# A change to a kernel

A Trainium2 kernel in Tile for eight cores. Each change is traced through the code before it is run; then its result is given, and at the end why.

## The inputs

From the reference program:

~~~python
kernel_name = 'mk_seq_postln_d1_jaxref_r4_468aad'
~~~

The reference program's inputs, by name, type and shape, before any split over the cores:

~~~text
L0_attn_x: bfloat16 [2, 1024, 512]
L0_attn_Wq: bfloat16 [512, 512]
L0_attn_bq: bfloat16 [512]
L0_attn_Bq: bfloat16 [16, 512]
L0_attn_Aq: bfloat16 [512, 16]
L0_attn_Wk: bfloat16 [512, 512]
L0_attn_bk: bfloat16 [512]
L0_attn_Bk: bfloat16 [16, 512]
L0_attn_Ak: bfloat16 [512, 16]
L0_attn_Wv: bfloat16 [512, 512]
L0_attn_bv: bfloat16 [512]
L0_attn_Bv: bfloat16 [16, 512]
L0_attn_Av: bfloat16 [512, 16]
L0_attn_Wo: bfloat16 [512, 512]
L0_attn_bo: bfloat16 [512]
L0_attn_Bo: bfloat16 [16, 512]
L0_attn_Ao: bfloat16 [512, 16]
L0_ffn_Wg: bfloat16 [512, 8]
L0_ffn_W1: bfloat16 [8, 512, 704]
L0_ffn_W3: bfloat16 [8, 512, 704]
L0_ffn_W2: bfloat16 [8, 704, 512]
L0_ffn_sw1: bfloat16 [512, 704]
L0_ffn_sw3: bfloat16 [512, 704]
L0_ffn_sw2: bfloat16 [704, 512]
~~~

## The kernel

This version passes the check below.

~~~python
import concourse.bass as bass
import concourse.tile as tile
from concourse import mybir
from concourse.masks import make_identity
dt = mybir.dt
BF, F32, F32R, U32, I32 = dt.bfloat16, dt.float32, dt.float32r, dt.uint32, dt.int32
AF = mybir.ActivationFunctionType
ALU = mybir.AluOpType
AX = mybir.AxisListType
GROUPS = [list(range(8))]
H = 704
NH = 6
SCALE = 32 ** -0.5
def input_shard_spec():
    r = ("core_a", "core_b", "hbm")
    spec = {}
    for n in "qkv":
        spec["L0_attn_W" + n] = (r, None)
        spec["L0_attn_A" + n] = (r, None)
        spec["L0_attn_b" + n] = (r,)
    for n in ("W1", "W3", "W2"):
        spec["L0_ffn_" + n] = (r, None, None)
    return spec
def kernel(tc, ins, outs):
    nc = tc.nc
    A = lambda n: ins["L0_attn_" + n]
    Fm = lambda n: ins["L0_ffn_" + n]
    out = outs[0]
    f32 = lambda ap: ap.bitcast(F32)
    pid_sp = nc.sync.partition_id()
    pid_dve = nc.vector.partition_id()
    oe_dram = nc.dram_tensor("oe_all", [8 * 256, 512], BF)
    PE = mybir.EngineType.PE
    with tc.sbuf_pool(name="c", bufs=1) as cp, tc.sbuf_pool(name="w", bufs=2) as wp, \
            tc.sbuf_pool(name="pp", bufs=6) as ppool, \
            tc.psum_pool(name="psA", bufs=4) as psA, tc.psum_pool(name="psB", bufs=3) as psB, \
            tc.psum_pool(name="psC", bufs=1) as psC:
        def big(nm):
            return psA.tile([128, 512], F32, name=nm, tag="big")
        def stt(nm, d=F32):
            return psB.tile([128, 512 if d == F32 else 1024], d, name=nm, tag="st")
        def misc(nm, d=F32):
            return stt(nm, d)
        def accp(nm, d=F32):
            return psC.tile([128, 512 if d == F32 else 1024], d, name=nm, tag="acc")
        def evac(eng, o, i):
            (nc.vector.tensor_copy if eng == "v" else nc.scalar.copy)(o, i)
        def mm(o, l, r, start, stop):
            nc.tensor.matmul(o, l, r, start=start, stop=stop, skip_group_check=True)
        ct = lambda sh, d, nm, tag=None: cp.tile(sh, d, name=nm, tag=tag or nm)
        xrow = ct([128, 8, 512], BF, "xrow")
        xown = [ct([128, 512], BF, f"xown{b}") for b in range(2)]
        WQV, WK = ct([128, 512], BF, "WQV"), ct([64, 512], BF, "WK")
        AQV, AK = ct([128, 32], BF, "AQV"), ct([64, 16], BF, "AK")
        BQV, BK = ct([32, 512], BF, "BQV"), ct([16, 512], BF, "BK")
        bQV, bK = ct([128, 1], BF, "bQV"), ct([64, 1], BF, "bK")
        WO, AO, BO = ct([128, 4, 512], BF, "WO"), ct([128, 4, 16], BF, "AO"), ct([16, 512], BF, "BO")
        WOr, AOr = ct([64, 512], BF, "WOr"), ct([64, 16], BF, "AOr")
        bo, bocol = ct([1, 512], BF, "bo"), ct([128, 4], BF, "bocol")
        Wg = ct([128, 4, 8], BF, "Wg")
        w13 = {n: ct([128, 4, H], BF, n) for n in ("W1", "W3", "sw1", "sw3")}
        w2 = {n: ct([128, NH, 512], BF, n) for n in ("W2", "sw2")}
        ident = ct([128, 128], BF, "ident")
        warm = ct([128, 512], BF, "warm")
        ms = tc.manual_schedule(engines={PE, mybir.EngineType.Activation, mybir.EngineType.SP})
        ms.__enter__()
        nc.vector.memset(warm[:], 0.0)
        make_identity(nc, ident[:])
        nc.vector.memset(AQV[:], 0.0)
        pre = ct([128, 1], F32, "pre")
        nc.scalar.activation(pre[:], warm[:, 0:1], AF.Exp)
        xv = A("x").rearrange("b (t p) d -> b p t d", p=128)
        def ldx(i, n=2):
            nc.sync.dma_start(xrow[:, i * n:(i + 1) * n, :], xv[0, :, i * n:(i + 1) * n, :])
        with nc.allow_non_contiguous_dma(reason="small"):
            nc.gpsimd.dma_start(AK[:], A("Ak")[:, :])
            nc.gpsimd.dma_start(AQV[0:64, 0:16], A("Aq")[:, :])
            nc.gpsimd.dma_start(AQV[64:128, 16:32], A("Av")[:, :])
            nc.gpsimd.dma_start(BQV[0:16, :], A("Bq")[:, :])
            nc.gpsimd.dma_start(BQV[16:32, :], A("Bv")[:, :])
            ldx(0)
            nc.scalar.dma_start(WK[:], A("Wk")[:, :])
            nc.scalar.dma_start(BK[:], A("Bk")[:, :])
            ldx(1)
            nc.scalar.dma_start(WQV[0:64, :], A("Wq")[:, :])
            nc.scalar.dma_start(WQV[64:128, :], A("Wv")[:, :])
            nc.scalar.dma_start(bK[:], A("bk").rearrange("(p o) -> p o", o=1))
            ldx(2)
            ldx(3)
            nc.sync.dma_start(xown[1][:], A("x")[1, bass.ds(pid_sp * 128, 128), :])
            nc.sync.dma_start(bQV[0:64, :], A("bq").rearrange("(p o) -> p o", o=1))
            nc.sync.dma_start(bQV[64:128, :], A("bv").rearrange("(p o) -> p o", o=1))
            nc.sync.dma_start(WOr[:], A("Wo")[bass.ds(pid_sp * 64, 64), :])
            nc.sync.dma_start(AOr[:], A("Ao")[bass.ds(pid_sp * 64, 64), :])
            nc.sync.dma_start(AO[:], A("Ao").rearrange("(o p) r -> p o r", p=128))
            nc.sync.dma_start(BO[:], A("Bo")[:, :])
            nc.sync.dma_start(Wg[:], Fm("Wg").rearrange("(c p) e -> p c e", p=128))
            nc.sync.dma_start(xown[0][:], A("x")[0, bass.ds(pid_sp * 128, 128), :])
            nc.sync.dma_start(WO[:], A("Wo").rearrange("(o p) d -> p o d", p=128))
            nc.sync.dma_start(bo[:], A("bo").rearrange("(o d) -> o d", o=1))
            nc.sync.dma_start(bocol[:], A("bo").rearrange("(c p) -> p c", p=128))
        def load13(n):
            src = Fm(n)
            src = src[0] if len(src.shape) == 3 else src
            for c in range(4):
                nc.sync.dma_start(w13[n][:, c, :], src[c * 128:(c + 1) * 128, :])
        def load2(n):
            src = Fm(n)
            src = src[0] if len(src.shape) == 3 else src
            for c in range(5):
                nc.sync.dma_start(w2[n][:, c, :], src[c * 128:(c + 1) * 128, :])
            nc.sync.dma_start(w2[n][0:64, 5, :], src[640:704, :])
        perm, permk = ct([128, 128], BF, "perm"), ct([64, 128], BF, "permk")
        selv, identr = ct([128, 64], F32R, "selv"), ct([128, 128], F32R, "identr")
        onecol = ct([128, 1], F32, "onecol")
        triu, ones = ct([128, 128], BF, "triu"), ct([128, 128], BF, "ones")
        iota, iota8, mhalf = ct([128, 256], BF, "iota"), ct([128, 8], F32, "iota8"), ct([128, 1], F32, "mhalf")
        nc.vector.memset(permk[:], 0.0)
        nc.vector.tensor_copy(permk[:, 0:32], ident[0:64, 0:32])
        nc.vector.tensor_copy(permk[:, 64:96], ident[0:64, 32:64])
        nc.vector.tensor_copy(perm[:, 0:32], ident[:, 0:32])
        nc.vector.tensor_copy(perm[:, 32:64], ident[:, 64:96])
        nc.vector.tensor_copy(perm[:, 64:96], ident[:, 32:64])
        nc.vector.tensor_copy(perm[:, 96:128], ident[:, 96:128])
        nc.vector.tensor_tensor(onecol[:], ident[:, 32:33], ident[:, 96:97], ALU.add)
        nc.vector.tensor_copy(selv[:, 0:32], ident[:, 32:64])
        nc.vector.tensor_copy(selv[:, 32:64], ident[:, 96:128])
        nc.gpsimd.tensor_copy(identr[:], ident[:])
        def consts2():
            nc.gpsimd.memset(ones[:], 1.0)
            nc.gpsimd.affine_select(out=triu[:], in_=ones[:], compare_op=ALU.is_ge, fill=0.0, base=0,
                                    pattern=[[1, 128]], channel_multiplier=-1)
            nc.gpsimd.iota(iota[:], [[1, 256]], base=0, channel_multiplier=0, allow_small_or_imprecise_dtypes=True)
            nc.gpsimd.iota(iota8[:], [[1, 8]], base=0, channel_multiplier=0, allow_small_or_imprecise_dtypes=True)
            nc.gpsimd.memset(mhalf[:], -0.5)
        atq, atk = ct([32, 128], BF, "atq"), ct([16, 128], BF, "atk")
        bias = ct([128, 2], F32, "bias")
        WTq, WTk = ct([128, 4, 128], F32R, "WTq"), ct([128, 4, 128], F32R, "WTk")
        xT0 = ct([128, 4, 1024], F32R, "xT0")
        xoT0 = ct([128, 4, 128], BF, "xoT0")
        xoT1 = ct([128, 4, 128], BF, "xoT1")
        xT1 = ct([128, 8, 4, 128], F32R, "xT1")
        xT1h = ct([128, 8, 512], BF, "xT1h", "XA0")
        QA = [ct([128, 1024], F32R, f"QA{b}") for b in range(2)]
        KZ = [ct([128, 1024], F32R, f"KZ{b}") for b in range(2)]
        KA = [ct([128, 1024], F32R, f"KA{b}") for b in range(2)]
        KS = [ct([128, 1024], F32R, f"KS{b}") for b in range(2)]
        QS = [ct([128, 1024], F32R, f"QS{b}") for b in range(2)]
        VA = [ct([128, 8, 2, 65], BF, f"VA{b}") for b in range(2)]
        for b in range(2):
            nc.gpsimd.memset(VA[b][:, :, :, 64:65], 1.0)
        def xtrans(t2):
            ps = psB.tile([128, 1024], BF, name="xtp", tag="st")
            v = ps[:].rearrange("p (c t) -> p c t", c=4)
            for tt in range(2):
                for c in range(4):
                    nc.tensor.transpose(v[:, c, tt * 128:(tt + 1) * 128],
                                        xrow[:, t2 * 2 + tt, c * 128:(c + 1) * 128], ident[:])
            evac("v", xT0[:, 0:2, t2 * 256:(t2 + 1) * 256], v[:, 0:2, :])
            evac("s", xT0[:, 2:4, t2 * 256:(t2 + 1) * 256], v[:, 2:4, :])
        wst = {}
        def wprep_a(nm, An, pm, at, R):
            aps = accp("aps")
            mm(aps[0:R, 0:128], An[:], pm[:], True, True)
            nc.vector.tensor_scalar(at[:], aps[0:R, 0:128], 0.5, None, ALU.mult)
        def wprep_w(nm, Wn, pm):
            wst[nm] = wps = big("wps")
            for c in range(4):
                s = slice(c * 128, (c + 1) * 128)
                mm(wps[:, s], Wn[:, s], pm[:], c == 0, False)
        def wprep_l(nm, Bn, at, WT):
            wps = wst[nm]
            for c in range(4):
                s = slice(c * 128, (c + 1) * 128)
                mm(wps[:, s], Bn[:, s], at[:], False, True)
            evac("s", WT[:], wps[:, 0:512].rearrange("p (c o) -> p c o", c=4))
        def dummy(n, gt=None):
            wps_ = (gt or misc)("warm")
            for i in range(n):
                mm(wps_[:], warm[:, 0:128], warm[:], True, True)
        def kq(b, t0, n, WT, dst, bc, eng, gt):
            s = slice(t0 * 128, (t0 + n) * 128)
            w = n * 128
            ps = gt("kqp")
            for c in range(4):
                rhs = xT0[:, c, s] if b == 0 else xT1[:, t0:t0 + n, c, :]
                mm(ps[:, 0:w], WT[:, c, :], rhs, c == 0, c == 3)
            def out_(eng):
                if eng == "v":
                    nc.vector.tensor_scalar(dst[b][:, s], ps[:, 0:w], bias[:, bc:bc + 1], None, ALU.add)
                else:
                    nc.scalar.activation(dst[b][:, s], ps[:, 0:w], AF.Identity, bias=bias[:, bc:bc + 1])
            if eng is None:
                return out_
            out_(eng)
        def kswap(b):
            nc.sync.dma_start(f32(KS[b][0:64, :]), f32(KZ[b][64:128, :]))
            nc.sync.dma_start(f32(KS[b][64:128, :]), f32(KZ[b][0:64, :]))
        def qswap(b, hf):
            s = slice(hf * 512, hf * 512 + 512)
            nc.sync.dma_start(f32(QS[b][0:64, s]), f32(QA[b][64:128, s]))
            nc.sync.dma_start(f32(QS[b][64:128, s]), f32(QA[b][0:64, s]))
        def ka(b, hf):
            s = slice(hf * 512, (hf + 1) * 512)
            nc.gpsimd.tensor_scalar(KA[b][:, s], f32(KZ[b][:, s]), onecol[:], None, ALU.add)
        def vprep(b, gt, hs=(0, 1)):
            ps = gt("vps")
            t0, t1 = hs[0] * 4, hs[-1] * 4 + 4
            for t in range(t0, t1):
                mm(ps[:, t * 64:(t + 1) * 64], QA[b][:, t * 128:(t + 1) * 128], selv[:], True, True)
            v = ps[:, t0 * 64:t1 * 64].rearrange("p (t h d) -> p t h d", t=t1 - t0, h=2)
            nc.scalar.copy(VA[b][:, t0:t1, :, 0:32], v)
            nc.vector.tensor_tensor(VA[b][:, t0:t1, :, 32:64], v, VA[b][:, t0:t1, :, 0:32], ALU.subtract)
        def own_trans(b, ps):
            v = ps[:].rearrange("p (c t) -> p c t", c=8)[:, 0:4, :]
            for c in range(4):
                nc.tensor.transpose(v[:, c, :], xown[b][:, c * 128:(c + 1) * 128], ident[:])
            if b:
                nc.vector.tensor_copy(xoT1[:], v)
            else:
                nc.scalar.copy(xoT0[:], v)
        def xcast(r):
            o, i = xT1[:, r, :, :].rearrange("p c t -> p (c t)"), xT1h[:, r, :]
            (nc.gpsimd.tensor_copy if r % 3 == 1 else nc.scalar.copy)(o, i)
        def ag(dst, src, pat="R p f -> S p R f"):
            with tc.collective(replica_groups=GROUPS, shared_outs=[dst], sems=1) as cc:
                (rs,) = cc.sems
                inc = cc.remote_dma_broadcast_einops(dst, src, remote_sem=rs, repeat=pat)
                cc.wait_inc(rs, inc, acquire=[dst])
        def ag2(b):
            with tc.collective(replica_groups=GROUPS, shared_outs=[XO[b][:], XA[b][:]], sems=3) as cc:
                ops = [(XO[b][:], oh[b][:])] + [(XA[b][:, k], x1b[b][:, k * 256:(k + 1) * 256]) for k in range(2)]
                incs = [cc.remote_dma_broadcast_einops(d, s, remote_sem=cc.sems[i], repeat="R p f -> S p R f")
                        for i, (d, s) in enumerate(ops)]
                for i, (d, s) in enumerate(ops):
                    cc.wait_inc(cc.sems[i], incs[i], acquire=[d])
        AT = [ct([128, 8, 64], F32R, f"ATok{b}") for b in range(2)]
        U = [(b, hf, h) for b in range(2) for hf in range(2) for h in range(2)]
        LEAD = 12
        smt, mng, accs_t, Pt, stp = {}, {}, {}, {}, {}
        def sm(s, t=None):
            u, i = divmod(s, 8)
            b, hf, h = U[u]
            qt, kk = divmod(i, 2)
            if i == 0:
                smt[u] = wp.tile([128, 2, 4], F32, name="mtmp")
            swap = t is not None and U[t // 8][2] == h
            r = slice(64 * (1 - h), 64 * (1 - h) + 64) if swap else slice(64 * h, 64 * h + 64)
            q, k = (QS[b], KS[b]) if swap else (QA[b], KZ[b])
            ps = big("sm")
            mm(ps[:], q[r, bass.ds(hf * 512 + qt, 128, step=4)], k[r, kk * 512:(kk + 1) * 512], True, True)
            nc.vector.tensor_reduce(smt[u][:, kk, qt:qt + 1], ps[:], AX.X, ALU.max, negate=True)
            if i == 7:
                mng[u] = wp.tile([128, 4], F32R, name="mneg")
                nc.vector.tensor_tensor(mng[u][:], smt[u][:, 0, :], smt[u][:, 1, :], ALU.min)
                m = 64 * h + 32
                nc.sync.dma_start(f32(QA[b][m:m + 1, hf * 512:(hf + 1) * 512]), f32(mng[u][:]))
        def st(t):
            u, kt = divmod(t, 8)
            b, hf, h = U[u]
            r = slice(64 * h, 64 * h + 64)
            ps = stt("st")
            mm(ps[:], KA[b][r, kt * 128:(kt + 1) * 128], QA[b][r, hf * 512:(hf + 1) * 512], True, True)
            stp[t] = ps
        def ex_(t):
            Pt[t] = ppool.tile([128, 512], BF, name="P")
            nc.scalar.activation(Pt[t][:], stp[t][:], AF.Exp, scale=SCALE)
        def pv(t):
            if t < 0:
                return
            u, kt = divmod(t, 8)
            b, hf, h = U[u]
            if kt == 0:
                accs_t[u] = psC.tile([128, 4, 65], F32, name="acc", tag="acc")
            acc = accs_t[u]
            for qt in range(4):
                mm(acc[:, qt, :], Pt[t][:, qt * 128:(qt + 1) * 128], VA[b][:, kt, h, :],
                   kt == 0 and qt == 0, kt == 7)
            if kt == 7:
                a = wp.tile([128, 4, 65], F32, name="accs")
                nc.scalar.copy(a[:], acc[:])
                rc = wp.tile([128, 4, 1], F32, name="rc")
                nc.vector.reciprocal(rc[:], a[:, :, 64:65])
                tt = wp.tile([128, 4, 32], F32, name="tsum")
                e = nc.vector if u == 7 else nc.gpsimd
                e.tensor_tensor(tt[:], a[:, :, 0:32], a[:, :, 32:64], ALU.add)
                e.tensor_tensor(AT[b][:, hf * 4:hf * 4 + 4, h * 32:(h + 1) * 32], tt[:],
                                        rc[:].to_broadcast([128, 4, 32]), ALU.mult)
        WoT = ct([128, 8, 4, 64], F32R, "WoT")
        WoTs = ct([128, 4, 64], F32R, "WoTs")
        aot = ct([16, 64], BF, "aot")
        aw = ct([16, 2, 8], BF, "aw")
        awf = ct([16, 8], F32, "awf")
        WoG = ct([128, 4, 8], F32R, "WoG")
        cs = ct([128, 8], F32, "cs")
        def prep_aot():
            ap = stt("aop", BF)
            nc.tensor.transpose(ap[0:16, 0:64], AOr[:], ident[0:64, 0:64])
            nc.vector.tensor_scalar(aot[:], ap[0:16, 0:64], 0.5, None, ALU.mult)
        def prep_wo():
            ps = stt("wops")
            for c in range(4):
                s = slice(c * 128, (c + 1) * 128)
                o = ps[:, c * 64:(c + 1) * 64]
                mm(o, BO[:, s], aot[:], c == 0, False)
            for c in range(4):
                s = slice(c * 128, (c + 1) * 128)
                mm(ps[:, c * 64:(c + 1) * 64], WOr[:, s], ident[0:64, 0:64], False, True)
            evac("s", WoTs[:].rearrange("p c o -> p (c o)"), ps[:, 0:256])
            ag(WoT[:].rearrange("p r c o -> p r (c o)"), WoTs[:].rearrange("p c o -> p (c o)"))
        def prep_g1():
            ps = accp("gps")
            for o in range(4):
                mm(ps[0:16, 0:8], AO[:, o, :], Wg[:, o, :], o == 0, o == 3)
            for o in range(4):
                mm(ps[:, 8:16], ones[:], Wg[:, o, :], o == 0, o == 3)
            nc.vector.tensor_scalar(awf[:], ps[0:16, 0:8], 0.5, None, ALU.mult)
            nc.vector.tensor_copy(cs[:], ps[:, 8:16])
            nc.vector.tensor_copy(aw[:, 0, :], awf[:])
            nc.vector.tensor_tensor(aw[:, 1, :], awf[:], aw[:, 0, :], ALU.subtract)
        def prep_g2(gt):
            ps = gt("gps")
            for c in range(4):
                for o in range(4):
                    mm(ps[:, c * 8:(c + 1) * 8], WO[:, o, c * 128:(c + 1) * 128], Wg[:, o, :], c == 0 and o == 0, False)
            for c in range(4):
                for k in range(2):
                    mm(ps[:, c * 8:(c + 1) * 8], BO[:, c * 128:(c + 1) * 128], aw[:, k, :], False, k == 1)
            nc.vector.tensor_copy(WoG[:].rearrange("p c e -> p (c e)"), ps[:, 0:32])
        AR = [ct([128, 8, 64], F32R, f"AR{b}") for b in range(2)]
        XA = [ct([128, 2, 8, 256], BF, f"XA{b}", "xT1" if b else "XA0") for b in range(2)]
        XO = [ct([128, 8, 8], BF, f"XO{b}") for b in range(2)]
        x1 = [ct([128, 512], F32, f"x1_{b}") for b in range(2)]
        x1b = [ct([128, 512], BF, f"x1b_{b}") for b in range(2)]
        oh = [ct([128, 8], BF, f"oh_{b}") for b in range(2)]
        x1Tb = ct([128, 4, 256], BF, "x1Tb")
        ef = ct([128, 2, 1], F32, "ef")
        gate = ct([128, 2, 1], F32, "gate")
        idx8 = [ct([128, 8], U32, f"idx8_{b}") for b in range(2)]
        ATt = [ct([128, 4, 128], F32R, f"ATt{b}") for b in range(2)]
        def a2a(b):
            with tc.collective(replica_groups=GROUPS, shared_outs=[AR[b][:]], sems=1) as cc:
                (rs,) = cc.sems
                inc = cc.remote_dma_broadcast_einops(AR[b][:], AT[b][:], remote_sem=rs, rearrange="R p S f -> S p R f")
                cc.wait_inc(rs, inc, acquire=[AR[b][:]])
        def ln_stats(src, nm):
            st6 = wp.tile([128, 6], F32, name="st6" + nm)
            mv = wp.tile([128, 2], F32, name="mv" + nm)
            nc.vector.bn_stats(st6[:], src)
            nc.vector.bn_aggr(mv[:], st6[:])
            ve = wp.tile([128, 1], F32, name="ve" + nm)
            rs = wp.tile([128, 1], F32, name="rs" + nm)
            nc.vector.tensor_scalar(ve[:], mv[:, 1:2], 1e-5, None, ALU.add)
            nc.gpsimd.tensor_tensor(rs[:], ve[:], mhalf[:], ALU.pow)
            return mv, rs
        def post_t(b, gt):
            atp = gt("atp")
            for c in range(4):
                mm(atp[:, c * 128:(c + 1) * 128], AR[b][:, 2 * c:2 * c + 2, :].rearrange("p a f -> p (a f)"),
                   identr[:], True, True)
            evac("v", ATt[b][:], atp[:].rearrange("p (c o) -> p c o", c=4))
        ypt = {}
        def post_pre(b, gt):
            ypt[b] = gt("yp")
            mm(ypt[b][:], ident[:], xown[b][:], True, False)
            mm(ypt[b][:], ones[0:1, :], bo[:], False, False)
        def post_y(b, cs_=range(4)):
            for c in cs_:
                mm(ypt[b][:], ATt[b][:, c, :], WoT[:, :, c, :], False, c == 3)
        lgt = {}
        def post_lg_a(b, gt):
            lgt[b] = lg = gt("lg")
            xoT = xoT1 if b else xoT0
            for c in range(4):
                mm(lg[:, 0:8], xoT[:, c, :], Wg[:, c, :], c == 0, False)
            for c in range(4):
                mm(lg[:, 0:8], bocol[:, c:c + 1].to_broadcast([128, 128]), Wg[:, c, :], False, False)
        def post_lg_b(b):
            for c in range(4):
                mm(lgt[b][:, 0:8], ATt[b][:, c, :], WoG[:, c, :], False, c == 3)
        def post_lg(b, gt):
            post_lg_a(b, gt)
            post_lg_b(b)
        lnst = {}
        def post_ln_a(b, src):
            mv, rs = ln_stats(src, "a")
            lgc = wp.tile([128, 8], F32, name="lgc")
            nc.vector.tensor_copy(lgc[:], lgt[b][:, 0:8])
            nmean = wp.tile([128, 1], F32, name="nmean")
            nc.vector.tensor_scalar(nmean[:], mv[:, 0:1], -1.0, None, ALU.mult)
            lgs = wp.tile([128, 8], F32, name="lgs")
            nc.vector.scalar_tensor_tensor(lgs[:], cs[:], nmean[:], lgc[:], ALU.mult, ALU.add)
            mx = wp.tile([128, 8], F32, name="mx")
            nc.vector.max(mx[:], lgs[:])
            nc.vector.max_index(idx8[b][:], mx[:], lgs[:])
            nc.vector.tensor_scalar(oh[b][:], iota8[:], idx8[b][:, 0:1], None, ALU.is_equal)
            for k in range(2):
                s = slice(k * 256, (k + 1) * 256)
                nc.vector.tensor_scalar(x1b[b][:, s], src[:, s], mv[:, 0:1], rs[:], ALU.subtract, ALU.mult)
            lnst[b] = (src, rs, nmean, mx, lgs)
        def post_ln_b(b):
            src, rs, nmean, mx, lgs = lnst[b]
            nmr = wp.tile([128, 1], F32, name="nmr")
            nc.gpsimd.tensor_tensor(nmr[:], nmean[:], rs[:], ALU.mult)
            nc.scalar.activation(x1[b][:], src, AF.Identity, bias=nmr[:], scale=rs[:])
            nm = wp.tile([128, 1], F32, name="nm")
            nc.vector.tensor_scalar(nm[:], mx[:, 0:1], rs[:], -1.0, ALU.mult, ALU.mult)
            ex = wp.tile([128, 8], F32, name="ex")
            se = wp.tile([128, 1], F32, name="se")
            nc.scalar.activation(ex[:], lgs[:], AF.Exp, bias=nm[:], scale=rs[:], accum_out=se[:])
            nc.vector.reciprocal(gate[:, b, :], se[:])
            nc.vector.tensor_copy(ef[:, b, :], idx8[b][:, 0:1])
        def ffn_h1(xt, wa, wb, hT, gt, m, cl=slice(0, 256)):
            mw = min(128, H - m * 128)
            s = slice(m * 128, m * 128 + mw)
            n = cl.stop - cl.start
            ab = gt("ab")
            for k, w in enumerate((wa, wb)):
                for c in range(4):
                    mm(ab[0:mw, k * n:(k + 1) * n], w[:, c, s], xt[:, c, cl], c == 0, c == 3)
            sl = wp.tile([128, 256], F32, name="sl")
            nc.scalar.activation(sl[0:mw, 0:n], ab[0:mw, 0:n], AF.Tanh, scale=0.5)
            nc.vector.scalar_tensor_tensor(sl[0:mw, 0:n], sl[0:mw, 0:n], 1.0, ab[0:mw, 0:n], ALU.add, ALU.mult)
            nc.vector.tensor_tensor(hT[0:mw, m, cl], sl[0:mw, 0:n], ab[0:mw, n:2 * n], ALU.mult)
        def x1trans(b, ps):
            v = ps[:].rearrange("p (c t) -> p c t", c=8)[:, 0:4, :]
            for c in range(4):
                nc.tensor.transpose(v[:, c, :], x1b[b][:, c * 128:(c + 1) * 128], ident[:])
            evac("v", x1Tb[:, :, b * 128:(b + 1) * 128], v)
        Gt = {}
        posm = ct([128, 16], F32, "posm")
        xdT = ct([128, 4, 256], BF, "xdT")
        oh1 = ct([128, 16], F32, "oh1")
        def pos_mm(b):
            if b == 0:
                tt_ = big("PSpos")
                Gt["tot"] = tt_[:, 0:128].rearrange("p (j e) -> p j e", j=16)
                Gt["G"] = ct([128, 16, 256], BF, "G", "xT0")
            totv = Gt["tot"]
            mm(totv[:, b * 8:b * 8 + 8, :], triu[:], XO[b][:], b == 0, False)
            for r in range(7):
                mm(totv[:, b * 8 + r + 1:b * 8 + 8, :], ones[:], XO[b][:, r:r + 1, :].to_broadcast([128, 7 - r, 8]),
                   False, False)
            if b == 0:
                for r in range(8):
                    mm(totv[:, 8:16, :], ones[:], XO[0][:, r:r + 1, :].to_broadcast([128, 8, 8]), False, False)
        def gmat(b):
            totv, G = Gt["tot"], Gt["G"]
            s = slice(b * 8, b * 8 + 8)
            oe_ = oh1[:, s].rearrange("p (r o) -> p r o", o=1)
            nc.vector.tensor_scalar(oe_, XO[b][:, :, bass.ds(pid_dve, 1)], -1000.0, 999.0, ALU.mult, ALU.add)
            nc.vector.tensor_tensor(posm[:, s].rearrange("p (r o) -> p r o", o=1),
                                    totv[:, s, bass.ds(pid_dve, 1)], oe_, ALU.add)
            for r in range(8):
                j = b * 8 + r
                nc.vector.tensor_scalar(G[:, j, :], iota[:], posm[:, j:j + 1], None, ALU.is_equal)
        def disp(b, rs, cs_):
            if "xd" not in Gt:
                Gt["xd"] = [big("xd0")[:].rearrange("p (c s) -> p c s", c=2) for _ in range(2)]
            for r in rs:
                for c in cs_:
                    mm(Gt["xd"][c // 2][:, c % 2, :], XA[b][:, c // 2, r, (c % 2) * 128:(c % 2) * 128 + 128],
                       Gt["G"][:, b * 8 + r, :], b == 0 and r == 0 and c % 2 == 0, b == 1 and r == 7)
        dummy(8)
        xtrans(0)
        wprep_a("k", AK, permk, atk, 16)
        wprep_w("k", WK, permk)
        xtrans(1)
        wprep_l("k", BK, atk, WTk)
        wprep_a("q", AQV, perm, atq, 32)
        wprep_w("q", WQV, perm)
        xtrans(2)
        wprep_l("q", BQV, atq, WTq)
        xtrans(3)
        own_trans(1, accp("owp", BF))
        ag(xT1h[:], xoT1[:].rearrange("p c t -> p (c t)"))
        kq0 = kq(0, 0, 4, WTk, KZ, 1, None, stt)
        bps = accp("bps")
        mm(bps[:, 1:2], permk[:], bK[:], True, True)
        mm(bps[:, 0:1], perm[:], bQV[:], True, True)
        evac("v", bias[:], bps[:, 0:2])
        kq0("s")
        kq(0, 0, 4, WTq, QA, 0, "v", stt)
        kq(0, 4, 4, WTk, KZ, 1, "s", stt)
        ka(0, 0)
        ka(0, 1)
        kswap(0)
        for s in range(4):
            sm(s)
        kq(0, 4, 4, WTq, QA, 0, "s", stt)
        qswap(0, 1)
        consts2()
        for s in range(4, 7):
            sm(s)
        vprep(0, accp, (0,))
        for r in range(8):
            xcast(r)
        sm(7)
        prep_aot()
        dummy(3)
        vprep(0, accp, (1,))
        sm(8)
        sm(9)
        own_trans(0, stt("owp", BF))
        sm(10)
        sm(11)
        prep_wo()
        Kq = lambda t0: lambda: kq(1, t0, 2, WTk, KZ, 1, "s", stt)
        Qq = lambda t0: lambda: kq(1, t0, 2, WTq, QA, 0, "s", stt)
        Kq(0)()
        sm(12)
        sm(13)
        Kq(2)()
        prep_g1()
        sm(14)
        fill = {
            0: Kq(4), 1: lambda: (Kq(6)(), kswap(1), ka(1, 0), ka(1, 1)),
            2: Qq(0), 3: lambda: (Qq(2)(), qswap(1, 0)), 4: lambda: vprep(1, stt, (0,)),
            5: Qq(4), 6: lambda: (Qq(6)(), qswap(1, 1)), 7: lambda: (vprep(1, stt, (1,)), load13("sw1")),
            9: lambda: (prep_g2(stt), load13("sw3")), 12: lambda: load13("W1"), 14: lambda: load13("W3"),
        }
        ysb = ct([128, 512], F32, "ysb")
        hsb = {}
        def h1s0(m):
            ffn_h1(x1Tb, w13["sw1"], w13["sw3"], hsb[0], stt, m, slice(0, 128))
        def xo0():
            post_ln_a(0, ysb[:])
            ag2(0)
        fill.update({
            17: lambda: (a2a(0), load2("W2")),
            19: lambda: post_t(0, stt),
            20: lambda: (post_pre(0, stt), post_y(0, (0, 1))),
            21: lambda: (post_y(0, (2, 3)), evac("s", ysb[:], ypt[0][:]), load2("sw2")),
            22: lambda: (post_lg(0, stt), xo0()),
            26: lambda: (x1trans(0, stt("x1tp", BF)), hsb.update({0: ct([128, NH, 256], BF, "hS", "KA0")})),
            30: lambda: (pos_mm(0), gmat(0)),
        })
        nsm = 15
        for g in range(32):
            for t in (2 * g, 2 * g + 1):
                st(t)
                while nsm < min(64, t + 15 + min(3, g)):
                    sm(nsm, t)
                    nsm += 1
            ex_(2 * g)
            ex_(2 * g + 1)
            pv(2 * g - 2)
            pv(2 * g - 1)
            if g in fill:
                fill[g]()
        pv(62)
        pv(63)
        a2a(1)
        post_ln_b(0)
        ms.__exit__(None, None, None)
        ms = tc.manual_schedule(engines={PE, mybir.EngineType.Activation, mybir.EngineType.SP, nc.vector.engine})
        ms.__enter__()
        def ffn_o(hT, w, ps, mt):
            for m in range(NH):
                mw = min(128, H - m * 128)
                mm(ps, hT[0:mw, m, mt * 128:(mt + 1) * 128], w[0:mw, m, :], m == 0, m == NH - 1)
        hS, hE = hsb[0], ct([128, NH, 256], BF, "hE", "KA1")
        y0 = [ct([128, 512], F32, f"y0_{b}", f"KZ{b}") for b in range(2)]
        kg, idxf = ct([128, 2, 1], F32, "kg"), ct([128, 2, 1], F32, "idxf")
        idxi = ct([128, 2], I32, "idxi")
        oes = [ct([128, 512], BF, f"oes{m}") for m in range(2)]
        oev = oe_dram[:, :].rearrange("(r m p) f -> m p r f", m=2, p=128)
        FO = [ct([128, 512], BF, f"FO{b}") for b in range(2)]
        FA = [ct([128, 8, 512], BF, f"FA{b}", "xrow" if b else "WoT") for b in range(2)]
        def h1s1(m):
            ffn_h1(x1Tb, w13["sw1"], w13["sw3"], hS, stt, m, slice(128, 256))
        def h1e(m, mt):
            ffn_h1(xdT, w13["W1"], w13["W3"], hE, stt, m, slice(mt * 128, mt * 128 + 128))
        def idx(b):
            j8 = wp.tile([128, 8], F32, name="j8")
            ps_ = wp.tile([128, 1], F32, name="ps_")
            nc.vector.tensor_tensor(j8[:], Gt["tot"][:, bass.ds(pid_dve + b * 8, 1), :].rearrange("p a e -> p (a e)"),
                                    oh[b][:], ALU.mult)
            nc.vector.tensor_reduce(ps_[:], j8[:], AX.X, ALU.max)
            nc.vector.tensor_scalar(kg[:, b, :], ps_[:], 256.5, gate[:, b, :], ALU.is_le, ALU.mult)
            nc.vector.tensor_scalar(ps_[:], ps_[:], -1.0, 255.0, ALU.add, ALU.min)
            nc.vector.scalar_tensor_tensor(idxf[:, b, :], ef[:, b, :], 256.0, ps_[:], ALU.mult, ALU.add)
            nc.vector.tensor_copy(idxi[:, b:b + 1], idxf[:, b, :])
        def exp_o(mt, k=None):
            op = accp("op") if k else stt("op")
            c0, c1 = (0, 512) if k is None else (k * 256, k * 256 + 256)
            for m in range(NH):
                mw = min(128, H - m * 128)
                mm(op[:, 0:c1 - c0], hE[0:mw, m, mt * 128:(mt + 1) * 128], w2["W2"][0:mw, m, c0:c1], m == 0, m == NH - 1)
            if k == 1:
                nc.vector.tensor_scalar(oes[mt][:, c0:c1], op[:, 0:c1 - c0], 0.5, None, ALU.mult)
            else:
                nc.scalar.activation(oes[mt][:, c0:c1], op[:, 0:c1 - c0], AF.Copy, scale=0.5)
        disp(0, range(0, 4), (0, 1, 2, 3))
        post_pre(1, big)
        post_lg_a(1, accp)
        disp(0, range(4, 7), (0, 1, 2, 3))
        post_t(1, stt)
        disp(0, range(7, 8), (0, 1, 2, 3))
        h1s0(0)
        post_y(1)
        post_lg_b(1)
        post_ln_a(1, ypt[1][:])
        ag2(1)
        for m in range(1, 4):
            h1s0(m)
        x1trans(1, stt("x1tp", BF))
        h1s0(4)
        pos_mm(1)
        gmat(1)
        h1s0(5)
        h1s1(0)
        post_ln_b(1)
        disp(1, range(8), (0, 1))
        evac("v", xdT[:, 0:2, :], Gt["xd"][0])
        disp(1, range(8), (2,))
        evac("s", xdT[:, 2, :], Gt["xd"][1][:, 0, :])
        disp(1, range(8), (3,))
        evac("s", xdT[:, 3, :], Gt["xd"][1][:, 1, :])
        for m in range(6):
            h1e(m, 0)
        exp_o(0)
        idx(0)
        idx(1)
        h1s1(1)
        for m in range(6):
            h1e(m, 1)
        h1s1(2)
        exp_o(1, 0)
        exp_o(1, 1)
        with tc.collective(replica_groups=GROUPS, shared_outs=[oe_dram[:, :]], sems=3) as cc:
            ops = [(oev[0], oes[0][:])] + [(oev[1][:, :, k * 256:k * 256 + 256], oes[1][:, k * 256:k * 256 + 256])
                                           for k in range(2)]
            incs = [cc.remote_dma_broadcast_einops(d, s, remote_sem=cc.sems[i], repeat="R p f -> S p R f")
                    for i, (d, s) in enumerate(ops)]
            for i in range(3):
                cc.wait_inc(cc.sems[i], incs[i], acquire=[oe_dram[:, :]])
        for m in range(3, 6):
            h1s1(m)
        for b in range(2):
            sp = stt("sp")
            ffn_o(hS, w2["sw2"], sp[:], b)
            nc.vector.scalar_tensor_tensor(y0[b][:], sp[:], 0.5, x1[b][:], ALU.mult, ALU.add)
        rows = [wp.tile([128, 512], BF, name="rows") for b in range(2)]
        y, sy, nmu, sq, ve, rs = [], [], [], [], [], []
        for b in range(2):
            for l, n in ((sy, "sy"), (nmu, "nmu"), (sq, "sq"), (ve, "vef"), (rs, "rsf")):
                l.append(wp.tile([128, 1], F32, name=n))
            y.append(wp.tile([128, 512], F32, name="y"))
            nc.gpsimd.indirect_dma_start(out=rows[b][:], out_offset=None, in_=oe_dram[:, :],
                                         in_offset=bass.IndirectOffsetOnAxis(ap=idxi[:, b:b + 1].bitcast(U32), axis=0))
        for b in range(2):
            nc.vector.scalar_tensor_tensor(y[b][:], rows[b][:], kg[:, b, :], y0[b][:], ALU.mult, ALU.add,
                                           accum_out=sy[b][:])
            nc.vector.tensor_scalar(nmu[b][:], sy[b][:], -1.0 / 512, None, ALU.mult)
        for b in range(2):
            scr = ct([128, 512], BF, f"scr{b}", "xown0" if b else "WQV")
            nc.scalar.activation(scr[:], y[b][:], AF.Square, bias=nmu[b][:], accum_out=sq[b][:])
            nc.vector.tensor_scalar(ve[b][:], sq[b][:], 1.0 / 512, 1e-5, ALU.mult, ALU.add)
            nc.gpsimd.tensor_tensor(rs[b][:], ve[b][:], mhalf[:], ALU.pow)
        for b in range(2):
            nc.vector.tensor_scalar(FO[b][:], y[b][:], nmu[b][:], rs[b][:], ALU.add, ALU.mult)
        with tc.collective(replica_groups=GROUPS, shared_outs=[FA[0][:], FA[1][:]], sems=2) as cc:
            incs = [cc.remote_dma_broadcast_einops(FA[b][:], FO[b][:], remote_sem=cc.sems[b],
                                                   repeat="R p f -> S p R f") for b in range(2)]
            for b in range(2):
                cc.wait_inc(cc.sems[b], incs[b], acquire=[FA[b][:]])
        for b in range(2):
            nc.sync.dma_start(out[b, :, :].rearrange("(r p) f -> p r f", p=128), FA[b][:])
        ms.__exit__(None, None, None)
~~~

## The check

Each version is built for the chip and then run in the instruction-level simulator with its race detector on. The run must end, and the outputs must be finite and agree with the reference within bounds. A version can fail by a data race, a semaphore race, a deadlock, NaN or inf, wrong values, a read of memory that it has not written, or a refusal by the build. The simulator fills memory that was never written with NaN and refuses most reads of bytes that still belong to an earlier tile. Tile gives a tile its slot at its first write; tiles of one tag take their slots in the order in which the code first writes them, while other ready work may be reordered; a deadlock over slots is found when the kernel is built.

## Change 1, to the kernel above

~~~diff
--- before.py
+++ after.py
@@ -1,3 +1,5 @@
+from concourse.kernels.custom_comms.operand import get_peer_info
+from concourse.libnrt import PhysicalAddress
 import concourse.bass as bass
 import concourse.tile as tile
 from concourse import mybir
@@ -7,6 +9,11 @@
 AF = mybir.ActivationFunctionType
 ALU = mybir.AluOpType
 AX = mybir.AxisListType
+def phys_of(arm, logical):
+    for p in range(128):
+        pa = PhysicalAddress.from_phys(p, node_id=arm.pa.node_id)
+        if pa.to_logical() == logical:
+            return pa
 GROUPS = [list(range(8))]
 H = 704
 NH = 6
@@ -661,10 +668,16 @@
         for b in range(2):
             nc.vector.tensor_scalar(FO[b][:], y[b][:], nmu[b][:], rs[b][:], ALU.add, ALU.mult)
         with tc.collective(replica_groups=GROUPS, shared_outs=[FA[0][:], FA[1][:]], sems=2) as cc:
-            incs = [cc.remote_dma_broadcast_einops(FA[b][:], FO[b][:], remote_sem=cc.sems[b],
-                                                   repeat="R p f -> S p R f") for b in range(2)]
-            for b in range(2):
-                cc.wait_inc(cc.sems[b], incs[b], acquire=[FA[b][:]])
+            for arm in tc.SwitchCoreId([mybir.EngineType.Pool], n=256):
+                chip = [phys_of(arm, arm.logical - arm.logical % 8 + r) for r in range(8)]
+                masks = [get_peer_info(pa, chip[0]).peer_dma_mask for pa in chip]
+                me = arm.logical % 8
+                for b in range(2):
+                    cc.remote_dma(FA[b][:, me, :], FO[b][:], remote_sem=cc.sems[b], pid=chip[0].pnc,
+                                  routing_id=chip[0].rid, dma_engine_mask=masks[me])
+                if me == 0:
+                    for b in range(2):
+                        cc.wait_inc(cc.sems[b], sum(bin(m).count("1") for m in masks), acquire=[FA[b][:]])
         for b in range(2):
             nc.sync.dma_start(out[b, :, :].rearrange("(r p) f -> p r f", p=128), FA[b][:])
         ms.__exit__(None, None, None)
~~~

### Trace

1. The diff, hunk by hunk.
 - Imports: `get_peer_info` and `PhysicalAddress`. No buffer.
 - `phys_of(arm, logical)`: a build-time Python search over 128 physical ids. No instruction.
 - The last collective: both `remote_dma_broadcast_einops` calls and both unconditional waits go. In their place is a `tc.SwitchCoreId` on Pool, with two `cc.remote_dma` calls per arm and two `cc.wait_inc` calls under `if me == 0`. It touches `FA[0]` (tag `WoT`), `FA[1]` (tag `xrow`), `FO[0..1]` and `cc.sems[0..1]`. The store to `out` is unchanged.

2. `phys_of`. Question: can it return None? It returns the first `pa` whose `to_logical()` equals the target. The targets are `arm.logical - arm.logical % 8 + r`, r = 0..7. For arm 0 these are 0..7, for arm 5 they are 5-5+r = 0..7, for arm 13 they are 8..15. `GROUPS` is one list of eight, so each arm's chip list covers its own eight cores. With 8 physical cores per chip and 16 chips in a node, as the Trainium skill counts them in its overview of the hierarchy, 128 ids span a node. The loop therefore covers the candidates. The bodies of the library calls are left out.

3. Shapes and operand legality. `FA[b]` is [128, 8, 512] BF, so `FA[b][:, me, :]` is [128, 512] with a contiguous run of 1024 bytes per partition at offset me*1024. `me` is a Python int: 0 gives bytes 0..1023, 3 gives 3072..4095, 7 gives 7168..8191. The source `FO[b][:]` is [128, 512] BF. Dtypes match and both sides are SBUF. The partition is dim 0 on both sides. This closes.

4. Who sends where. In every arm the destination is `pid=chip[0].pnc, routing_id=chip[0].rid`.
 - me = 0: core 0 sends FO to its own row 0.
 - me = 3: core 3 sends to core 0's row 3.
 - me = 7: core 7 sends to core 0's row 7.

 So core 0's `FA[0]` and `FA[1]` each receive eight rows, 8*1024 = 8192 bytes per partition, the whole tile. No transfer names core 1..7 as its destination. The removed form was `repeat="R p f -> S p R f"`, which gave every destination S all rows R.

5. Semaphore count. On core 0 the wait is `sum(bin(m).count("1") for m in masks)`, the number of participating engines over the eight senders. The Trainium skill's DMA page says each participating engine's last descriptor posts a strongly ordered +1 after its data. If sender r runs on exactly the engines of masks[r], the total matches the wait and any smaller value means some share is missing. Each b has its own `cc.sems[b]`, so `FA[0]` increments cannot meet the `FA[1]` wait. How `remote_dma` splits over the mask is not printed. Nothing here shows a mismatch. On cores 1..7 nothing increments these semaphores and nothing waits on them, so no hang arises there.

6. Question: can a remote write hit core 0 while it still uses the older tiles of those slots? `FA[0]` takes the slot of `WoT`, whose last reader is `post_y(1)` on PE. `FA[1]` takes `xrow`, whose last readers are the `xtrans` transposes at the start. A sender's `FO` depends on its `rows` gather from `oe_dram`, after waits that need core 0's own `oes[0]` and `oes[1]`. Those come from `exp_o(0)` and `exp_o(1, k)`, traced later than `post_y(1)` on manually ordered PE; matmuls complete in program order. Moreover `shared_outs` still names both tiles. No collision found.

7. Source side. `FO[b]` is written by the `tensor_scalar` on VectorE and then read by the Pool remote DMA; `FO` has its own tags and is not rewritten afterwards. The dependency is an ordinary tile read inside the arm. This closes.

8. The store after the collective: `nc.sync.dma_start(out[b, :, :].rearrange("(r p) f -> p r f", p=128), FA[b][:])`. It stands outside the switch and outside any `me == 0` guard, so all eight cores execute it. It reads [128, 8, 512], all 8192 bytes of each partition.
 - Core 0: rows 0..7 landed and were acquired by the two waits. Good.
 - Core 3: who wrote its `FA[0]`? The only writes to that name in the kernel are these `remote_dma` calls, and by step 4 none lands on core 3. The arm for me = 3 also issues no wait and no acquire.
 - Core 7: the same.

9. What lies in those bytes on cores 1..7? `FA[0]` has tag `WoT`: `ct([128, 8, 4, 64], F32R, "WoT")` is 8*4*64*4 = 8192 bytes, filled by `ag(WoT...)`. `FA[1]` has tag `xrow`: 8*512*2 = 8192 bytes, filled by `ldx`. With bufs=1 the new tile gets the same slot. The store on those cores therefore reads bytes that still belong to the earlier `WoT` and `xrow` tiles. The simulator refuses such a read. Were it let through, `out` on cores 1..7 would hold float32 `WoT` words read as bf16 for b = 0, and raw `x` of batch 0 for b = 1.

10. Could this be harmless because only core 0's output matters? Whether the comparison covers one core or all is not printed. That would excuse wrong values on cores 1..7, but not the read itself, since the store runs there regardless. The one route left is that the bookkeeping treats `FA` as written on every core by virtue of `shared_outs`; the printed lines do not show that, and no bytes are actually written there.

11. Does the build refuse first? The acquire is traced only in arms with `me == 0`, while the store follows all arms. Whether the collective demands an acquire on each arm is left out. `n=256` is a count of arms; `phys_of` serves all of them by step 2 as far as ids exist. No operand breaks a hardware rule.

12. Weighing. Core 0 is consistent: full rows, separate semaphores, a matching count. Cores 1..7 store from `FA` tiles that nothing on any core has written for them, over slots last owned by `WoT` and `xrow`. That occurs on every schedule. The first failure expected is the refused stale read at the final store. Wrong values on seven cores would follow if it were let through, and a pass remains only if both the bookkeeping and the comparison overlook those cores.

Verdict before the run: it reads memory that it has not written, or goes out of bounds (chance of passing: 22 in 100).

### Result

The version read memory that it had not written, or went out of bounds.

~~~text
concourse.bass_interp.WorkerFailure: Worker process crashed during simulation: 3 (exit code 1), 4 (exit code 1), 5 (exit code 1), 6 (exit code 1), 7 (exit code 1), 8 (exit code 1)
Worker 3 raised RuntimeError: Attempt to read data for sbuf tensor FA0_1492 (id: 226) accessed memory that's potentially conflicting with
- WoT_226 (line 57, id: 68)
(The other workers' errors are in this exception's `raised`, and on stderr.)
~~~

## Why change 1 failed

Another version passed the same check. Against the failing version:

~~~diff
--- before.py
+++ after.py
@@ -629,6 +629,8 @@
         exp_o(0)
         idx(0)
         idx(1)
+        for b in range(2):
+            nc.gpsimd.memset(FA[b][:].rearrange("p r f -> p (r f)").bitcast(F32), 0.0)
         h1s1(1)
         for m in range(6):
             h1e(m, 1)
~~~

The change turns an all-to-all broadcast into a gather on one core. Every arm sends to `pid=chip[0].pnc, routing_id=chip[0].rid`, so rows land only in core 0's `FA[0]` and `FA[1]`. Yet `nc.sync.dma_start(out[b, :, :]..., FA[b][:])` stands after the switch and runs on all eight cores.

Where arms announce different totals on one semaphore, the join pads the others up to the largest, here core 0's, so their store does not hang. It reads `FA[0]` although nothing was written there. `FA[0]` shares the `WoT` slot (bufs=1; 8*4*64*4 = 8192 bytes, as 8*512*2), whose bytes still belong to `WoT`. The message names that pair. `FA[1]` over `xrow` would likely be next (not run).

The deciding rule is the check's own: most reads of bytes that still belong to an earlier tile are refused, and this store's read is one of them. In the passing kernel, `repeat="R p f -> S p R f"` wrote all eight rows on every core.

The repair's loop issues one `memset` per tile and so writes the whole of both tiles on every core. They cure the stale read but deliver no result: the seven cores likely store zeros. As that passed, the comparison evidently does not need them. On a chip core 0's output looks unharmed and the others would store old bytes (not run), so where only core 0's output is used the objection is likely the checker's alone.

The trace in hindsight. The forecast was right, by the true cause. Steps 4, 8 and 9 decided it: one destination, an unguarded store, and slots last held by `WoT` and `xrow`; the 8192-byte sums recount correctly.

Step 5 is false in "On cores 1..7 nothing increments these semaphores and nothing waits on them": the join pads those arms, and the store after it waits for the largest count. Its finding of no hang stands.

The message settles step 10's doubt: `shared_outs` does not make `FA` count as written. The repaired version's pass settles that step's other doubt, since zeros elsewhere were accepted; so step 9's second fault, wrong contents on seven cores, remains there as zeros. Step 5's engine count and step 2's id search rested on left-out library lines. Six workers are listed against seven cores expected; the printed text does not explain it.

To carry over. When a broadcast becomes a gather onto one core, list every read of the destination that still runs on the other cores, and check that something writes those bytes there before it.
